# A change to a kernel

A Trainium2 kernel in raw Bass. Each change is traced through the code before it is run; then its result is given, and at the end why.

## The inputs

The reference program's inputs, by name, type and shape:

~~~text
L0_attn_x: float32 [2, 2048, 256]
L0_attn_Wq: float32 [256, 256]
L0_attn_bq: float32 [256]
L0_attn_Wk: float32 [256, 256]
L0_attn_bk: float32 [256]
L0_attn_Wv: float32 [256, 256]
L0_attn_bv: float32 [256]
L0_attn_Wo: float32 [256, 256]
L0_attn_bo: float32 [256]
L0_ffn_gamma_x: float32 [256]
L0_ffn_gamma_slot: float32 [256]
L0_ffn_slot_embeds: float32 [8, 128, 256]
L0_ffn_w1: float32 [256, 1024]
L0_ffn_w2: float32 [1024, 256]
L0_c: float32 [2, 256]
L0_wmod: float32 [256, 1536]
L1_attn_ln_gamma: float32 [256]
L1_attn_ln_beta: float32 [256]
L1_attn_W_in: float32 [256, 1160]
L1_attn_b_in: float32 [1160]
L1_attn_A_log: float32 [8]
L1_attn_D_skip: float32 [8]
L1_attn_dt_bias: float32 [8]
L1_attn_W_out: float32 [512, 256]
L1_attn_b_out: float32 [256]
L1_ffn_gate_w: float32 [16, 256]
L1_ffn_Wg: float32 [16, 512, 256]
L1_ffn_Wu: float32 [16, 512, 256]
L1_ffn_Wd: float32 [16, 256, 512]
L1_ffn_Ws_g: float32 [512, 256]
L1_ffn_Ws_u: float32 [512, 256]
L1_ffn_Ws_d: float32 [256, 512]
L1_c: float32 [2, 256]
L1_wmod: float32 [256, 1536]
~~~

## The kernel

This version passes the check below. Parts that the changes do not touch are left out, as marked.

~~~python
import concourse.bass as bass
from concourse import mybir
from contextlib import ExitStack
F32 = mybir.dt.float32
BF16 = mybir.dt.bfloat16
I32 = mybir.dt.int32
U32 = mybir.dt.uint32
ALU = mybir.AluOpType
FR = mybir.dt.float32r
ACT = mybir.ActivationFunctionType
AX = mybir.AxisListType.X
P = 128
B, T, C = 2, 2048, 256
# ... lines 14 to 16 left out
GT = 4
GW = GT * P
NG = NTB // GT
NMOD = 6
SA, CA, GA, SB, CB, GB = range(NMOD)
# ... lines 22 to 29 left out
    def sb(name, shape, dt=F32):
        return ctx.enter_context(nc.sbuf_tensor(name, shape, dt))
# ... lines 32 to 55 left out
        sb, ps, sem = setup(nc, ctx)
# ... lines 57 to 100 left out
def modulation(nc, m, b, block, ctx, layer):
    sb, ps, sem = setup(nc, ctx)
# ... lines 103 to 107 left out
    names = "rows_ps neg mag sgn sgn2 scaled gated stored".split()
# ... lines 109 to 111 left out
    def _(sp):
        sp.wait_ge(s["gated"], 1)
        sp.wait_ge(s["scaled"], 1)
# ... lines 115 to 136 left out
    def _(dve):
# ... lines 138 to 142 left out
        nc.vector.tensor_scalar_add(scales, scales, 1.0).then_inc(s["scaled"], 1)
# ... lines 144 to 150 left out
        nc.vector.tensor_tensor(gates, mag[:], sgn[:], ALU.mult).then_inc(s["gated"], 1)
# ... lines 152 to 188 left out
    sb, ps, sem = setup(nc, ctx)
# ... lines 190 to 213 left out
def finish_stats(nc, sems, m, n0, n1, eps=LN_EPS):
# ... lines 215 to 218 left out
    def vector():
        dve.tensor_tensor(mean, st[:, :, 1], st[:, :, 4], ALU.add).then_inc(a, 1)
        dve.tensor_tensor(tmp, st[:, :, 1], st[:, :, 4], ALU.subtract).then_inc(a, 1)
# ... lines 222 to 232 left out
def attention_projections(nc, m):
    with ExitStack() as ctx:
        sb, ps, sem = setup(nc, ctx)
# ... lines 236 to 243 left out
        normed, cols_ready, cols_copied, t_ready, t_copied, q_ready, q_copied, k_ready, k_copied, v_ready, v_copied = [
            sem("a_" + n) for n in ("normed", "cols_ready", "cols_copied", "t_ready", "t_copied", "q_ready", "q_copied",
# ... lines 246 to 248 left out
        def _(dve):
            nc.vector.memset(m.v[:, :, C:C + 1], 1.0)
            def normalise(i, b):
                for k in range(GT):
                    t = bass.ds(b * NTB + i * GT + k, 1)
                    nc.vector.tensor_scalar(h[:, b, k, :], m.x[:, t, :].squeeze(1), m.mean[:, t], m.rstd[:, t],
                                            ALU.subtract, ALU.mult).then_inc(normed, 1)
            def group(i, b, last):
                n = i * B + b + 1
                if not last:
                    if not (isinstance(i, int) and i == 0 and b == 0):
                        dve.wait_ge(t_ready, n - 1)
                    normalise(i + b, 1 - b)
                dve.wait_ge(k_ready, n)
                for o in range(CH):
                    ins = nc.vector.tensor_scalar(m.kT[:, o, bass.ds(b * T + i * GW, GW)], pk[:, o, :], m.kb[:, o:o + 1],
                                                  None, ALU.add)
                ins.then_inc(k_copied, 1)
                dve.wait_ge(v_ready, n)
                nc.vector.tensor_tensor(m.v[:, bass.ds(b * NTB + i * GT, GT), 0:C], pv[:], over(m.vrow[:, b], GT),
                                        ALU.add).then_inc(v_copied, 1)
            normalise(0, 0)
            group(0, 0, False)
            group(0, 1, False)
            with dve.Fori(1, NG - 1) as i:
                group(i, 0, False)
                group(i, 1, False)
            group(NG - 1, 0, False)
            group(NG - 1, 1, True)
        @block.scalar
        def _(act):
# ... lines 280 to 282 left out
            def copy_t(i, b):
                act.wait_ge(t_ready, i * B + b + 1)
                for o in range(CH):
                    last = nc.scalar.activation(hT[:, b, o], pT[:, o], ACT.Identity, scale=cols[:, b, CA, o:o + 1],
                                                bias=cols[:, b, SA, o:o + 1])
                last.then_inc(t_copied, 1)
            copy_t(0, 0)
            def group(i, b, last=False):
                act.wait_ge(q_ready, i * B + b + 1)
                for o in range(CH):
                    ins = nc.scalar.activation(m.qT[:, o, bass.ds(b * T + i * GW, GW)], pq[:, o, :], ACT.Identity,
                                               bias=m.qb[:, o:o + 1])
                ins.then_inc(q_copied, 1)
                if not last:
                    copy_t(i + b, 1 - b)
            with act.Fori(0, NG - 1) as i:
                group(i, 0)
                group(i, 1)
            group(NG - 1, 0)
            group(NG - 1, 1, True)
        @block.tensor
        def _(pe):
            def transposes(i, b):
                n = i * B + b + 1
                pe.wait_ge(normed, n * GT)
# ... lines 308 to 311 left out
                last.then_inc(t_ready, 1)
# ... lines 313 to 319 left out
            def group(i, b, last_one=False):
                n = i * B + b + 1
                pe.wait_ge(t_copied, n)
                for dst, wt, free, done in ((pq, m.wq, q_copied, q_ready), (pk, m.wk, k_copied, k_ready)):
                    pe.wait_ge(free, n - 1)
                    for o in range(CH):
                        for k in range(CH):
                            last = nc.tensor.matmul(dst[:, o, :], wt[:, k, o * P:(o + 1) * P], hT[:, b, k, :],
                                                    start=k == 0, stop=k == CH - 1)
                    last.then_inc(done, 1)
                if not last_one:
                    transposes(i + b, 1 - b)
                pe.wait_ge(v_copied, n - 1)
                for j in range(GT):
                    for k in range(CH):
                        last = nc.tensor.matmul(pv[:, j, :], hT[:, b, k, j * P:(j + 1) * P], m.wvo[:, b, k, :],
                                                start=k == 0, stop=k == CH - 1)
                last.then_inc(v_ready, 1)
            with pe.Fori(0, NG - 1) as i:
                group(i, 0)
                group(i, 1)
            group(NG - 1, 0)
            group(NG - 1, 1, True)
def attention(nc, m, w):
    scale = float(C) ** -0.5
    with ExitStack() as ctx:
        sb, ps, sem = setup(nc, ctx)
# ... lines 347 to 354 left out
        q_staged, s_ready, masked, max_done, nmax_done, exp_done, t_ready, t_copied, pv_done, rden_done, x_done = [
            sem("b_" + n) for n in ("q_staged", "s_ready", "masked", "max_done", "nmax_done", "exp_done", "t_ready",
                                    "t_copied", "pv_done", "rden_done", "x_done")]
# ... lines 358 to 364 left out
        first = [max(it - 1, 0) for it in range(NTB)]
        nkeys = [NTB - f for f in first]
        ngroups = [-(-n // GT) for n in nkeys]
        before = [sum(ngroups[:it]) for it in range(NTB + 1)]
# ... lines 369 to 371 left out
        def _(pool):
            with pool.Fori(0, B) as b:
# ... lines 374 to 380 left out
        def _(pe):
            def scores(b, it):
                pe.wait_ge(q_staged, b * NTB + it + 1)
                pe.wait_ge(exp_done, b * NTB + it)
                for g in range(ngroups[it]):
                    w = width(it, g)
                    for k in range(CH):
                        last = nc.tensor.matmul(pS[:, g * GW:g * GW + w], qs[:, it % 2, k, :],
                                                m.kT[:, k, bass.ds(b * T + first[it] * P + g * GW, w)],
                                                start=k == 0, stop=k == CH - 1)
                last.then_inc(s_ready, 1)
            def transposes(b, it, g, n):
# ... lines 393 to 396 left out
                last.then_inc(t_ready, 1)
            def values(b, it, g, n):
                pe.wait_ge(t_copied, b * before[-1] + n + 1)
                for j in range(width(it, g) // P):
                    last = nc.tensor.matmul(pO[:, it % 2, 0:C + 1], pT[:, n % 2, j * P:(j + 1) * P],
                                            m.v[:, bass.ds(b * NTB + first[it] + g * GT + j, 1), :].squeeze(1),
                                            start=g == 0 and j == 0, stop=g * GT + j == nkeys[it] - 1)
                last.then_inc(pv_done, 1)
            with pe.Fori(0, B) as b:
                scores(b, 0)
                for it in range(NTB):
# ... lines 408 to 410 left out
                    pe.wait_ge(x_done, b * NTB + max(it - 1, 0))
# ... lines 412 to 419 left out
        def _(act):
            def exps(b, it):
# ... lines 422 to 426 left out
                nc.scalar.activation(pr[:, it % 2, 0:nkeys[it] * P], pS[:, 0:nkeys[it] * P], ACT.Exp,
                                     bias=nmax[:, it % 2:it % 2 + 1], scale=scale).then_inc(exp_done, 1)
            def copies(b, it):
                for g in range(ngroups[it]):
                    n = before[it] + g
                    act.wait_ge(t_ready, b * before[-1] + n + 1)
# ... lines 433 to 435 left out
            with act.Fori(0, B) as b:
# ... lines 437 to 443 left out
        def _(dve):
            def maxima(b, it):
# ... lines 446 to 451 left out
                nc.vector.tensor_scalar(nmax[:, it % 2:it % 2 + 1], nmax[:, it % 2:it % 2 + 1], -scale, None,
                                        ALU.mult).then_inc(nmax_done, 1)
            def update(b, it):
# ... lines 455 to 459 left out
                nc.vector.scalar_tensor_tensor(out=xt, in0=pO[:, it % 2, 0:C], scalar=r, in1=xt,
                                               op0=ALU.mult, op1=ALU.add).then_inc(x_done, 1)
                dve.wait_ge(x_done, b * NTB + it + 1)
                nc.vector.bn_stats(m.st[:, bass.ds(b * NTB + it, 1), :].squeeze(1), xt)
            with dve.Fori(0, B) as b:
# ... lines 465 to 475 left out
def row_norms(nc, m, ss, clamped, powed, n, value, dve_side):
    if dve_side:
        nc.vector.tensor_scalar(ss, ss, 1e-24, None, ALU.max).then_inc(clamped, 1)
    else:
        nc.gpsimd.wait_ge(clamped, value)
        nc.gpsimd.tensor_tensor(ss, ss, m.neghalf[:, 0:n], ALU.pow).then_inc(powed, 1)
def slot_norms(nc, m, b, block, ctx):
    sb, ps, sem = setup(nc, ctx)
# ... lines 484 to 486 left out
    b.powed, b.gammaed = sem("s_powed"), sem("s_gammaed")
# ... lines 488 to 495 left out
    def _(pool):
        pool.wait_ge(b.half_set, 1)
        row_norms(nc, m, ss[:], clamped, b.powed, E, 1, False)
    @block.vector
    def _(dve):
        dve.wait_ge(squared, E)
        row_norms(nc, m, ss[:], clamped, b.powed, E, 1, True)
        nc.vector.tensor_scalar(b.gamma[:], b.gamma[:], float(C) ** 0.5, None, ALU.mult).then_inc(b.gammaed, 1)
        nc.vector.tensor_scalar(m.gx[:], m.gx[:], float(C) ** 0.5, None, ALU.mult)
def slot_embeddings(nc, m, b, block, ctx):
    sb, ps, sem = setup(nc, ctx)
    pT = ps("s_pT", [P, CH, GW])
    scaled, t_ready, t_copied = sem("s_scaled"), sem("s_t_ready"), sem("s_t_copied")
    @block.vector
    def _(dve):
        dve.wait_ge(b.powed, 1)
        dve.wait_ge(b.gammaed, 1)
        for t in range(E):
            nc.vector.scalar_tensor_tensor(out=b.se[:, t], in0=b.se[:, t], scalar=b.ss[:, t:t + 1], in1=b.gamma[:],
                                           op0=ALU.mult, op1=ALU.mult).then_inc(scaled, 1)
        for a in range(E // GT):
            dve.wait_ge(t_ready, a + 1)
            nc.vector.tensor_copy(m.seT[:, :, a * GW:(a + 1) * GW], pT[:]).then_inc(t_copied, 1)
    @block.tensor
    def _(pe):
        pe.wait_ge(b.shaped, 1)
        for a in range(E // GT):
            pe.wait_ge(scaled, (a + 1) * GT)
# ... lines 524 to 528 left out
            last.then_inc(t_ready, 1)
def soft_mixture(nc, m):
    with ExitStack() as ctx:
        sb, ps, sem = setup(nc, ctx)
# ... lines 533 to 548 left out
        hg = work[:].rearrange("p s (k c) -> p s k c", c=C)[:, :, 0:GT, :]
# ... lines 550 to 552 left out
        names = ("own stat0 stat1 stat2 stat3 stat4 normed scaled shifted squared clamped powed xn_done xT_ready xT_copied "
                 "l_ready max_done nmax_done exp_done raw_done t_ready t_copied_a t_copied_d sl_ready rsum_done sl_scaled "
                 "h_ready h_done y_ready y_done r_ready cmax_done cnmax_done cexp_done pt_ready pt_copied o_ready "
                 "crs_done x_done spread").split()
# ... lines 557 to 577 left out
        def _(pool):
            pool.wait_ge(s["stat2"], 1)
            with pool.Fori(0, B) as b:
                rstd = m.rstd[:, bass.ds(b * NTB, NTB)]
                nc.gpsimd.tensor_tensor(rstd, rstd, m.neghalf[:, 0:NTB], ALU.pow).then_inc(s["stat4"], 1)
                nc.gpsimd.tensor_copy(own, m.mod[:, bass.ds(b, 1), SB:CB + 1, :].squeeze(1)).then_inc(s["own"], 1)
                pool.wait_ge(s["own"], b + 1)
                for g in range(NG):
                    n = b * NG + g + 1
                    hb = hg[:, g % 2]
                    pool.wait_ge(s["scaled"], n)
                    nc.gpsimd.tensor_tensor(hb, hb, over(own[:, 0], GT), ALU.add).then_inc(s["shifted"], 1)
                    row_norms(nc, m, ss[:, g * GT:(g + 1) * GT], s["clamped"], s["powed"], GT, n, False)
        @block.vector
        def _(dve):
            st_vector()
            def normalise(b, g):
                for k in range(GT):
                    t = bass.ds(b * NTB + g * GT + k, 1)
                    nc.vector.tensor_scalar(hg[:, g % 2, k, :], m.x[:, t, :].squeeze(1), m.mean[:, t], m.rstd[:, t],
                                            ALU.subtract, ALU.mult).then_inc(s["normed"], 1)
                dve.wait_ge(s["own"], b + 1)
                dve.wait_ge(s["normed"], (b * NG + g + 1) * GT)
                nc.vector.tensor_tensor(hg[:, g % 2], hg[:, g % 2], over(own[:, 1], GT), ALU.mult).then_inc(s["scaled"], 1)
            def rows(b, g):
                n = b * NG + g + 1
                dve.wait_ge(s["squared"], n * GT)
                row_norms(nc, m, ss[:, g * GT:(g + 1) * GT], s["clamped"], s["powed"], GT, n, True)
                dve.wait_ge(s["powed"], n)
                for k in range(GT):
                    t = g * GT + k
                    nc.vector.scalar_tensor_tensor(out=xn[:, t, :], in0=hg[:, g % 2, k, :], scalar=ss[:, t:t + 1],
# ... lines 610 to 617 left out
            def copy_t(b, key):
                n = at[key]
                dve.wait_ge(s["t_ready"], b * len(seq) + n + 1)
# ... lines 621 to 634 left out
            with dve.Fori(0, B) as b:
                dve.wait_ge(s["o_ready"], b * NTB)
                dve.wait_ge(s["stat4"], b + 1)
# ... lines 638 to 668 left out
                def update(b, t):
# ... lines 670 to 674 left out
                    nc.vector.scalar_tensor_tensor(out=xt, in0=pO[:, t % 2, 0:C], scalar=r, in1=xt,
                                                   op0=ALU.mult, op1=ALU.add).then_inc(s["x_done"], 1)
                    dve.wait_ge(s["x_done"], n)
# ... lines 678 to 691 left out
        def _(act):
            def exps(b, et):
# ... lines 694 to 696 left out
                nc.scalar.activation(work[:, et % 2], pL[:], ACT.Exp, bias=nmax[:, et % 2:et % 2 + 1],
                                     accum_out=esum[:, et % 2:et % 2 + 1]).then_inc(s["exp_done"], 1)
                nc.scalar.copy(raw[:, et, :], pL[:]).then_inc(s["raw_done"], 1)
            def cexps(b, t):
# ... lines 701 to 704 left out
                nc.scalar.activation(pc[:, t % 2], pL[:, t % 2 * NS:(t % 2 + 1) * NS], ACT.Exp,
                                     bias=cmax[:, t % 2:t % 2 + 1], accum_out=csum[:, t % 2:t % 2 + 1]).then_inc(s["cexp_done"], 1)
# ... lines 707 to 709 left out
            with act.Fori(0, B) as b0:
                b = b0
                for g in range(NG):
                    n = b * NG + g + 1
                    act.wait_ge(s["shifted"], n)
                    for k in range(GT):
                        if g or k:
                            act.wait_ge(s["squared"], b * NTB + g * GT + k)
                        nc.scalar.activation(sq, hg[:, g % 2, k, :], ACT.Square,
# ... lines 719 to 725 left out
                for et in range(E):
                    b = fresh(act, b0)
                    for g in range(2):
                        n = at["exp", et, g]
                        act.wait_ge(s["t_ready"], b * len(seq) + n + 1)
# ... lines 731 to 747 left out
        def _(pe):
# ... lines 749 to 758 left out
            def transposes(b, key):
# ... lines 760 to 770 left out
                last.then_inc(s["t_ready"], 1)
# ... lines 772 to 778 left out
            with pe.Fori(0, B) as b0:
                b = b0
                for g in range(NG):
                    pe.wait_ge(s["xn_done"], b * NTB + (g + 1) * GT)
                    if g == 0:
                        pe.wait_ge(s["pt_copied"], b * NTB)
                        pe.wait_ge(s["x_done"], b * NTB)
# ... lines 786 to 801 left out
                    if et + 1 < E:
                        logits(b, et + 1)
                    pe.wait_ge(s["exp_done"], b * E + et + 1)
                    pe.wait_ge(s["sl_scaled"], b * E + max(et - 1, 0))
                    transposes(b, ("exp", et, 0))
                    for g in range(NG):
                        if g + 1 < NG:
                            transposes(b, ("exp", et, g + 1))
                        slots(b, et, g)
                    if et:
                        pe.wait_ge(s["sl_scaled"], b * E + et)
                        transposes(b, ("slots", et - 1, 0))
                pe.wait_ge(s["sl_scaled"], b * E + E)
                transposes(b, ("slots", E - 1, 0))
                b = fresh(pe, b0)
                await_copy(pe, b, len(seq) - 1)
                pe.wait_ge(s["raw_done"], b * E + E)
                for a in range(SH):
                    for j in range(HT):
                        n = b * SH * HT + a * HT + j
                        if a or j >= 4:
                            pe.wait_ge(s["h_done"], n - 3)
                        for k in range(CH):
                            last = nc.tensor.matmul(pL[:, j % 4 * 512:(j % 4 + 1) * 512], m.w1[:, k, j * P:(j + 1) * P],
                                                    slotsT[:, k, a * 512:(a + 1) * 512], start=k == 0, stop=k == CH - 1)
                        last.then_inc(s["h_ready"], 1)
                    pe.wait_ge(s["h_done"], b * SH * HT + (a + 1) * HT)
                    for e in range(4):
                        et = a * 4 + e
                        if et >= 2:
                            pe.wait_ge(s["y_done"], b * E + et - 1)
                        for j in range(HT):
                            last = nc.tensor.matmul(pO[:, et % 2, 0:C], hid[:, j, e * P:(e + 1) * P], m.w2[:, j, :],
                                                    start=j == 0, stop=j == HT - 1)
                        last.then_inc(s["y_ready"], 1)
                def by_token(b, t):
                    pe.wait_ge(s["cexp_done"], b * NTB + max(t - 1, 0))
                    for e in range(E):
                        o = t % 2 * NS + e * P
                        last = nc.tensor.transpose(pL[:, o:o + P], raw[:, e, t * P:(t + 1) * P], m.ident[:])
                    last.then_inc(s["r_ready"], 1)
                def combine(b, t):
                    pe.wait_ge(s["pt_copied"], b * NTB + t + 1)
                    pe.wait_ge(s["x_done"], b * NTB + max(t - 1, 0))
                    for e in range(E):
                        last = nc.tensor.matmul(pO[:, t % 2, 0:C], pcT[:, t % 2, e, :], proc[:, e, :], start=e == 0, stop=e == E - 1)
                    last.then_inc(s["o_ready"], 1)
                b = fresh(pe, b0)
                pe.wait_ge(s["y_done"], b * E + E)
                by_token(b, 0)
                for t in range(NTB):
                    b = fresh(pe, b0)
                    n = b * NTB + t + 1
                    if t + 1 < NTB:
                        by_token(b, t + 1)
                    pe.wait_ge(s["cexp_done"], n)
                    pe.wait_ge(s["pt_copied"], n - 1)
                    for e in range(E):
                        last = nc.tensor.transpose(pT[:, e // 4, e % 4 * P:(e % 4 + 1) * P], pc[:, t % 2, e * P:(e + 1) * P], m.ident[:])
                    last.then_inc(s["pt_ready"], 1)
                    if t:
                        combine(b, t - 1)
                combine(b, NTB - 1)
STATE, HEADS = 64, 8
INNER = 2 * C
HD = INNER // HEADS
PROJ = 2 * INNER + 2 * STATE + HEADS
ZX = 2 * INNER
DT0 = ZX + 2 * STATE
def least(v):
    return max(v, 0) if isinstance(v, int) else v
def state_inputs(nc, m, w):
    with ExitStack() as ctx:
        sb, ps, sem = setup(nc, ctx)
        hg, un = sb("e_hg", [P, B, GT, C]), sb("e_un", [P, B, GT, C])
        ug = sb("e_ug", [P, B, CH, GW])
        gated = sb("e_gated", [P, B, GT, C])
        wdt = sb("e_wdt", [P, CH, HEADS])
        gb = sb("e_gb", [P, 2, CH])
        bout = sb("e_bout", [P, C])
# ... lines 882 to 891 stand in the diff
        block = ctx.enter_context(nc.Block())
        st_vector, st_gpsimd = finish_stats(nc, [s[f"stat{i}"] for i in range(5)], m, 0, NT)
        @block.sync
        def _(sp):
            sp.dma_start(b3[:, 0], w["b_in"][0:DT0].partition_broadcast(3)).then_inc(s["b_in"], 16)
            sp.dma_start(wdt[:], w["W_in"][:, DT0:PROJ].rearrange("(h p) n -> p h n", p=P)).then_inc(s["loaded"], 16)
            sp.dma_start(gb[:], w["ln_cols"]).then_inc(s["loaded"], 16)
            sp.dma_start(bout[:], w["b_out"].partition_broadcast(P)).then_inc(s["loaded"], 16)
            sp.dma_start(bdt[:], w["b_in"][DT0:PROJ].partition_broadcast(P)).then_inc(s["loaded"], 16)
            sp.dma_start(bdt2[:], w["dt_bias"].partition_broadcast(P)).then_inc(s["loaded"], 16)
            sp.dma_start(m.win, w["W_in"][:, 0:DT0].rearrange("(h p) n -> p h n", p=P)).then_inc(s["w_in"], 16)
            sp.dma_start(m.wout[:], w["W_out"].rearrange("(h p) n -> p h n", p=P)).then_inc(s["w_in"], 16)
            with sp.Fori(0, NG) as i:
                for b in range(B):
                    sp.wait_ge(s["t_copied"], i * B + b + 1)
                    sp.dma_start(m.uT[:, :, bass.ds(b * T + i * GW, GW)], ug[:, b]).then_inc(u_out[b], 16)
            for b in range(B):
                sp.wait_ge(u_out[b], 16 * NG)
        def split_bias():
            v = nc.vector
            v.memset(m.ones3[:], 1.0)
            v.wait_ge(s["b_in"], 16)
            for k in range(2):
                v.tensor_copy(m.bb[:, k], b3[:, k]).then_inc(s["b0"], 1)
                v.wait_ge(s["b0"], k + 1)
                v.tensor_tensor(b3[:, k + 1], b3[:, k], m.bb[:, k], ALU.subtract).then_inc(s["b1"], 1)
                v.wait_ge(s["b1"], k + 1)
            i3 = m.ident[0:3, :]
            v.tensor_scalar(b3[:, 0], m.bb[:, 0], i3[:, 0:1], None, ALU.mult).then_inc(s["b2"], 1)
            v.wait_ge(s["b2"], 1)
            v.scalar_tensor_tensor(out=b3[:, 0], in0=m.bb[:, 1], scalar=i3[:, 1:2], in1=b3[:, 0],
                                   op0=ALU.mult, op1=ALU.add).then_inc(s["b3"], 1)
            v.wait_ge(s["b3"], 1)
            v.scalar_tensor_tensor(out=m.bb[:, 0], in0=b3[:, 2], scalar=i3[:, 2:3], in1=b3[:, 0],
                                   op0=ALU.mult, op1=ALU.add)
        def steps(eng, step):
            step(0, 0, 0, first=True)
            step(1, 0, 1)
            with eng.Fori(1, NG - 1) as i:
                step(i * B, i, 0)
                step(i * B + 1, i, 1)
            step(NG * B - 2, NG - 1, 0)
            step(NG * B - 1, NG - 1, 1, last=True)
        @block.gpsimd
        def _(pool):
            st_gpsimd()
            def shift(n, b):
                pool.wait_ge(s["scaled"], n + 1)
                nc.gpsimd.tensor_tensor(hg[:, b], hg[:, b], over(m.mod[:, b, SA, :], GT), ALU.add).then_inc(s["shifted"], 1)
            def step(n, i, b, first=False, last=False):
                if not last:
                    shift(n + 1, 1 - b)
                pool.wait_ge(s["var_done"], n + 1)
                nc.gpsimd.tensor_tensor(rs[:, b], rs[:, b], m.neghalf[:, 0:GT], ALU.pow).then_inc(s["powed"], 1)
                pool.wait_ge(s["kept"], n + 1)
                nc.gpsimd.tensor_tensor(gated[:, b], gated[:, b], over(m.mod[:, b, GA, :], GT), ALU.mult).then_inc(s["gated"], 1)
            shift(0, 0)
            steps(pool, step)
        @block.vector
        def _(dve):
            st_vector()
            split_bias()
            dve.wait_ge(s["stat4"], 1)
            def normalise(n, i, b):
                for k in range(GT):
                    t = bass.ds(b * NTB + i * GT + k, 1)
                    nc.vector.tensor_scalar(hg[:, b, k, :], m.x[:, t, :].squeeze(1), m.mean[:, t], m.rstd[:, t],
                                            ALU.subtract, ALU.mult).then_inc(s["normed"], 1)
                dve.wait_ge(s["normed"], (n + 1) * GT)
                nc.vector.tensor_tensor(hg[:, b], hg[:, b], over(m.mod[:, b, CA, :], GT), ALU.mult).then_inc(s["scaled"], 1)
            def finish(n, i, b):
                xg = m.x[:, bass.ds(b * NTB + i * GT, GT), :]
                dve.wait_ge(s["gated"], n + 1)
                nc.vector.tensor_tensor(xg, xg, gated[:, b], ALU.add).then_inc(s["x_done"], 1)
                dve.wait_ge(s["d_ready"], n + 1)
                nc.vector.tensor_tensor(m.dt[:, bass.ds(b * NTB + i * GT, GT), :],
                                        pd[:, b, 0:GT * HEADS].rearrange("p (t h) -> p t h", h=HEADS),
                                        bdt[:].unsqueeze(1).to_broadcast([P, GT, HEADS]), ALU.add).then_inc(s["d_done"], 1)
            def step(n, i, b, first=False, last=False):
                if not last:
                    if not first:
                        dve.wait_ge(s["kept"], n)
                        dve.wait_ge(s["un_done"], n * GT)
                    normalise(n + 1, i + b, 1 - b)
                dve.wait_ge(s["shifted"], n + 1)
                for k in range(GT):
                    nc.vector.bn_stats(st2[:, b, k, :], hg[:, b, k, :]).then_inc(s["st2"], 1)
                dve.wait_ge(s["st2"], (n + 1) * GT)
                if not (isinstance(n, int) and n < 2):
                    dve.wait_ge(s["x_done"], n - 1)
                nc.vector.tensor_tensor(gated[:, b], hg[:, b], over(bout[:], GT), ALU.add).then_inc(s["kept"], 1)
                for k in range(GT):
                    nc.vector.bn_aggr(mv[:, b, k, :], st2[:, b, k, :]).then_inc(s["mv"], 1)
                dve.wait_ge(s["mv"], (n + 1) * GT)
                nc.vector.tensor_scalar(rs[:, b], mv[:, b, :, 1], LN_EPS, None, ALU.add).then_inc(s["var_done"], 1)
# ... lines 987 to 997 stand in the diff
            dve.wait_ge(s["loaded"], 80)
            nc.vector.tensor_tensor(bdt[:], bdt[:], bdt2[:], ALU.add).then_inc(s["bias"], 1)
            dve.wait_ge(s["bias"], 1)
            steps(dve, step)
# ... lines 1002 to 1024 stand in the diff
            with pe.Fori(0, NG) as i:
                for b in range(B):
                    n = i * B + b + 1
                    pe.wait_ge(s["un_done"], n * GT)
                    for h in range(CH):
                        for k in range(GT):
                            last = nc.tensor.transpose(pT[:, b, h, k * P:(k + 1) * P], un[:, b, k, h * P:(h + 1) * P], m.ident[:])
                    last.then_inc(s["t_ready"], 1)
                    pe.wait_ge(s["t_copied"], n)
                    for k in range(GT):
                        for h in range(CH):
                            last = nc.tensor.matmul(pd[:, b, k * HEADS:(k + 1) * HEADS], ug[:, b, h, k * P:(k + 1) * P],
                                                    wdt[:, h, :], start=h == 0, stop=h == CH - 1)
                    last.then_inc(s["d_ready"], 1)
def decays(nc, m, w):
    with ExitStack() as ctx:
        sb, ps, sem = setup(nc, ctx)
        NC_ = NT * HEADS
        raw = m.dt[:].rearrange("p t h -> p (t h)")
        a, e, u, d, z, l, lw, dA, cum = [sb("f_" + n, [P, NC_]) for n in ("a", "e", "u", "d", "z", "l", "lw", "dA", "cum")]
        neg = sb("f_neg", [P, HEADS])
        cumT = sb("f_cumT", [P, 2, P])
        pc, psf, pt, pT = [ps("f_" + n, [P, 512]) for n in ("pc", "psf", "pt", "pT")]
        names = ("loaded a0 a1 a2 a3 a4 v0 v1 v2 v3 v4 v5 v6 v7 v8 cum_ready cum_copied t_ready t_copied wog wogh").split()
        s = {n: sem("f_" + n) for n in names}
        block = ctx.enter_context(nc.Block())
        dt, wdt, ecum, cums = [m.cs[:, :, k, :] for k in range(4)]
        tiles = lambda t: t.rearrange("p (t h) -> p t h", h=HEADS)
        @block.sync
        def _(sp):
            sp.dma_start(neg[:], w["A_log"].partition_broadcast(P)).then_inc(s["loaded"], 16)
            sp.wait_ge(s["t_copied"], 1)
            sp.dma_start(m.cum_dram.rearrange("(a p) t -> p a t", p=P), cumT[:]).then_inc(s["loaded"], 16)
            sp.wait_ge(s["loaded"], 32)
        @block.scalar
        def _(act):
            nc.scalar.activation(a[:], raw, ACT.Abs).then_inc(s["a0"], 1)
            act.wait_ge(s["a0"], 1)
            nc.scalar.activation(e[:], a[:], ACT.Exp, scale=-1.0).then_inc(s["a1"], 1)
            act.wait_ge(s["loaded"], 16)
            nc.scalar.activation(neg[:], neg[:], ACT.Exp).then_inc(s["a2"], 1)
            act.wait_ge(s["v0"], 1)
            nc.scalar.activation(lw[:], u[:], ACT.Ln).then_inc(s["a3"], 1)
            act.wait_ge(s["wog"], B)
            nc.scalar.copy(m.wogh[:], m.wog).then_inc(s["wogh"], 1)
            act.wait_ge(s["cum_ready"], 1)
            nc.scalar.activation(ecum, tiles(pc[:, 0:NC_]), ACT.Exp)
            nc.scalar.activation(m.etot[:].rearrange("p t h -> p (t h)"), pt[0:STATE, 0:NC_], ACT.Exp)
            nc.scalar.activation(z[:], psf[:, 0:NC_], ACT.Exp).then_inc(s["a4"], 1)
        @block.vector
        def _(dve):
            for b in range(B):
                nc.vector.scalar_tensor_tensor(out=m.wog[:, b], in0=m.wout[:], scalar=0.5, in1=over(m.mod[:, b, GA, :], INNER // P),
                                               op0=ALU.mult, op1=ALU.mult).then_inc(s["wog"], 1)
            dve.wait_ge(s["a1"], 1)
            nc.vector.tensor_scalar_add(u[:], e[:], 1.0).then_inc(s["v0"], 1)
            dve.wait_ge(s["v0"], 1)
            nc.vector.tensor_scalar_add(d[:], u[:], -1.0).then_inc(s["v1"], 1)
            dve.wait_ge(s["v1"], 1)
            nc.vector.tensor_scalar(z[:], d[:], 0.0, None, ALU.is_equal).then_inc(s["v2"], 1)
            dve.wait_ge(s["v2"], 1)
            nc.vector.tensor_tensor(d[:], d[:], z[:], ALU.add).then_inc(s["v3"], 1)
            dve.wait_ge(s["v3"], 1)
            nc.vector.reciprocal(d[:], d[:]).then_inc(s["v4"], 1)
            nc.vector.tensor_tensor(z[:], z[:], e[:], ALU.mult).then_inc(s["v4"], 1)
            dve.wait_ge(s["v4"], 2)
            nc.vector.tensor_tensor(d[:], d[:], e[:], ALU.mult).then_inc(s["v5"], 1)
            dve.wait_ge(s["a3"], 1)
            dve.wait_ge(s["v5"], 1)
            nc.vector.tensor_tensor(l[:], lw[:], d[:], ALU.mult).then_inc(s["v6"], 1)
            dve.wait_ge(s["v6"], 1)
            nc.vector.tensor_tensor(l[:], l[:], z[:], ALU.add).then_inc(s["v6"], 1)
            dve.wait_ge(s["v6"], 2)
            nc.vector.scalar_tensor_tensor(out=dt, in0=tiles(raw), scalar=0.0, in1=tiles(l[:]),
                                           op0=ALU.max, op1=ALU.add).then_inc(s["v7"], 1)
            dve.wait_ge(s["a2"], 1)
            dve.wait_ge(s["v7"], 1)
            nc.vector.scalar_tensor_tensor(out=tiles(dA[:]), in0=dt, scalar=-1.0,
                                           in1=neg[:].unsqueeze(1).to_broadcast([P, NT, HEADS]),
                                           op0=ALU.mult, op1=ALU.mult).then_inc(s["v8"], 1)
            nc.vector.tensor_tensor(m.winl[:], m.win, m.winh[:].bitcast(F32), ALU.subtract)
# ... lines 1106 to 1111 left out
            nc.vector.tensor_tensor(m.wogl[:], m.wog, m.wogh[:].bitcast(F32), ALU.subtract)
            dve.wait_ge(s["t_ready"], 1)
            nc.vector.tensor_copy(cumT[:].rearrange("p a t -> p (a t)"), pT[:, 0:2 * P]).then_inc(s["t_copied"], 1)
        @block.tensor
        def _(pe):
# ... lines 1117 to 1123 left out
            last.then_inc(s["t_ready"], 1)
def state_space(nc, m, w):
    with ExitStack() as ctx:
        sb, ps, sem = setup(nc, ctx)
# ... lines 1128 to 1141 left out
        pz, px, pbc, pbt, py, pi, pst, pyT = [ps("g_p" + n, [P, 512]) for n in ("z", "x", "bc", "bt", "y", "i", "st", "yT")]
        po = pyT[:, 0:C]
        names = ("loaded ip_ready bc_copied xs_copied th_done bt_ready bt_copied g_ready gm_done "
                 "zr_done lcm_done le_done m_done dtx_done xw_done xD_done i_ready st_ready y_ready "
                 "t1_done t2_done y_done hs_done h_done yg_done yT_ready yh_done yl_done o_ready x_done uh_done ul_done "
# ... lines 1147 to 1152 left out
        def jobs(eng, step):
            step(None, (0, 0), (0, 1))
            step((0, 0), (0, 1), (1, 0))
            with eng.Fori(1, NTB - 1) as i:
# ... lines 1157 to 1164 left out
        def after(job):
            i, b = job
            return None if b and isinstance(i, int) and i == NTB - 1 else (i + b, 1 - b)
        @block.sync
        def _(sp):
            sp.dma_start(dskip[:], w["D_skip"].partition_broadcast(P)).then_inc(s["loaded"], 16)
            def stage(i, b):
                n = i * B + b
                t = b * NTB + i
                if not (isinstance(i, int) and i == 0):
# ... lines 1175 to 1184 left out
            with sp.Fori(1, NTB) as i:
# ... lines 1186 to 1188 left out
        def _(pool):
# ... lines 1190 to 1205 left out
            pool.wait_ge(s["loaded"], 16)
# ... lines 1207 to 1214 left out
        def _(act):
            def high(job):
                i, b = job
                n = num(job)
                if not (isinstance(i, int) and i == 0):
                    act.wait_ge(s["ip_ready"], n - 1)
                nc.scalar.copy(uh[:, b], m.uT[:, :, bass.ds((b * NTB + i) * P, P)]).then_inc(s["uh_done"], 1)
            def evacuate(job):
# ... lines 1223 to 1230 left out
                nc.scalar.activation(th[:], pz[:], ACT.Tanh, scale=0.5).then_inc(s["th_done"], 1)
# ... lines 1232 to 1260 left out
        def _(dve):
            nc.vector.memset(H[:], 0.0)
            def low(job):
# ... lines 1264 to 1266 left out
                if not (isinstance(i, int) and i == 0):
                    dve.wait_ge(s["ip_ready"], n - 1)
                nc.vector.tensor_tensor(ul[:, b], m.uT[:, :, bass.ds((b * NTB + i) * P, P)], uh[:, b].bitcast(F32),
                                        ALU.subtract).then_inc(s["ul_done"], 1)
# ... lines 1271 to 1284 left out
            def decay(job):
# ... lines 1286 to 1289 left out
                for h in range(HEADS):
                    nc.vector.tensor_scalar(dd[:, h, :], cumb[:, b, h, :], cs[:, b, 3, h:h + 1], 0.0,
                                            ALU.subtract, ALU.min).then_inc(s["lcm_done"], 1)
            def y_low(job):
                dve.wait_ge(s["yh_done"], num(job) + 1)
                nc.vector.tensor_tensor(yl[:].rearrange("p k t -> p (k t)"), pyT[:],
                                        yh[:].rearrange("p k t -> p (k t)").bitcast(F32), ALU.subtract).then_inc(s["yl_done"], 1)
# ... lines 1297 to 1321 left out
            def finish(job):
# ... lines 1323 to 1327 left out
                nc.vector.tensor_tensor(xt, xt, po, ALU.add).then_inc(s["x_done"], 1)
                dve.wait_ge(s["x_done"], n + 1)
# ... lines 1330 to 1344 left out
        def _(pe):
# ... lines 1346 to 1375 left out
            def step(prev, cur, nxt):
                if nxt:
                    project(nxt)
                if prev:
# ... lines 1380 to 1382 left out
                    pe.wait_ge(s["x_done"], n)
# ... lines 1384 to 1425 left out
def routing_scores(nc, m, w):
    with ExitStack() as ctx:
        sb, ps, sem = setup(nc, ctx)
# ... lines 1429 to 1437 left out
        names = ("loaded stat0 stat1 stat2 stat3 stat4 normed scaled shifted t_ready t_copied g_ready mx_done lg_done ex_done "
# ... lines 1439 to 1443 left out
        def tiles(n):
            first = n % B * NTB + n // B * GT
            return slice(first, first + GT)
        @block.sync
        def _(sp):
            sp.dma_start(gw[:], w["gate_wT"].rearrange("(h p) n -> p h n", p=P)).then_inc(s["loaded"], 16)
# ... lines 1450 to 1458 left out
        def _(pool):
            st_gpsimd()
            for n in range(NJ):
                hb = hx[:, n % NBUF, :, 0:C]
                pool.wait_ge(s["scaled"], n + 1)
                nc.gpsimd.tensor_tensor(hb, hb, over(m.mod[:, n % B, SB, :], GT), ALU.add).then_inc(s["shifted"], 1)
        @block.vector
        def _(dve):
            st_vector()
            dve.wait_ge(s["stat4"], 1)
            def normalise(n):
                if n >= NBUF:
                    dve.wait_ge(rows_out[n % NBUF], n // NBUF * 16)
                for k in range(GT):
                    t = slice(tiles(n).start + k, tiles(n).start + k + 1)
                    nc.vector.tensor_scalar(hx[:, n % NBUF, k, 0:C], m.x[:, t, :].squeeze(1), m.mean[:, t], m.rstd[:, t],
                                            ALU.subtract, ALU.mult).then_inc(s["normed"], 1)
                dve.wait_ge(s["normed"], (n + 1) * GT)
                hb = hx[:, n % NBUF, :, 0:C]
                nc.vector.tensor_tensor(hb, hb, over(m.mod[:, n % B, CB, :], GT), ALU.mult).then_inc(s["scaled"], 1)
            col = lambda t, n: t[:, n % 2].unsqueeze(2).to_broadcast([P, GT, EX])
            def centre(n):
# ... lines 1481 to 1484 left out
                nc.vector.tensor_tensor(lg[:, n % 2], pl, col(mx, n), ALU.subtract).then_inc(s["lg_done"], 1)
# ... lines 1486 to 1511 left out
        def _(act):
            def copy_t(n):
                act.wait_ge(s["t_ready"], n + 1)
# ... lines 1515 to 1524 left out
        def _(pe):
            def transposes(n):
                pe.wait_ge(s["shifted"], n + 1)
# ... lines 1528 to 1532 left out
                last.then_inc(s["t_ready"], 1)
# ... lines 1534 to 1551 left out
            pe.wait_ge(s["loaded"], 16)
# ... lines 1553 to 1560 left out
def shared_and_choice(nc, m, w, out):
    with ExitStack() as ctx:
        sb, ps, sem = setup(nc, ctx)
# ... lines 1564 to 1600 left out
        def groups(eng, group):
            with eng.Fori(0, SEARCHED // B) as i:
                for b in range(B):
                    group(i * B + b, i, b)
            for g in range(SEARCHED // B * B, NJ):
                group(g, g // B, g % B)
        @block.sync
        def _(sp):
            def group(g, i, b):
                sp.wait_ge(s["ob_done"], g + 1)
                sp.dma_start(out.rearrange("(t p) c -> p t c", p=P)[:, bass.ds(b * NTB + i * GT, GT), :],
                             ob[:, b]).then_inc(stored[b], 16)
            groups(sp, group)
# ... lines 1614 to 1631 left out
        def _(act):
            def group(g, i, b):
                for f in range(FT):
                    n = g * FT + f
                    act.wait_ge(s["gu_ready"], n + 1)
                    act.wait_ge(s["hid_done"], n - 1) if (f >= 2) else act.wait_ge(s["hid_done"], g * FT)
                    nc.scalar.activation(act_g[:, f % 2], pg[:, f % 2], ACT.Gelu).then_inc(s["gelu_done"], 1)
                    if isinstance(g, int) and g == NJ - 1:
                        places(f)
            def places(c):
                act.wait_ge(s["R0"], (c + 1) * NTB // CHUNKS * B)
                one = merged(part(R, c)[:, :, :, 1, :])
                nc.scalar.activation(one, one, ACT.Copy, scale=lid[:]).then_inc(s["R1"], 1)
            act.wait_ge(s["io"], 2)
            groups(act, group)
        @block.tensor
        def _(pe):
            def group(g, i, b):
                at = g if isinstance(g, int) else None
                for f in range(FT):
                    n = g * FT + f
                    if f >= 2:
                        pe.wait_ge(s["hid_done"], n - 1)
                    else:
                        pe.wait_ge(s["hid_done"], g * FT)
                    for dst, wt in ((pg, m.wg), (pu, m.wu)):
                        for k in range(CH):
                            last = nc.tensor.matmul(dst[:, f % 2], wt[:, k, f * P:(f + 1) * P],
                                                    m.hT[:, k, bass.ds(b * T + i * GW, GW)], start=k == 0, stop=k == CH - 1)
                    last.then_inc(s["gu_ready"], 1)
                    if at == NJ - 2 and f == 0:
                        by_token()
                    if at == NJ - 1 and f == FT - 1:
                        products()
                pe.wait_ge(s["hid_done"], (g + 1) * FT)
                pe.wait_ge(s["ga_done"], g)
                for t in range(GT):
                    for f in range(FT):
                        last = nc.tensor.matmul(po[:, t], hid[:, b, f, t * P:(t + 1) * P], m.wd[:, f, :],
                                                start=f == 0, stop=f == FT - 1)
                last.then_inc(s["o_ready"], 1)
# ... lines 1673 to 1686 left out
            groups(pe, group)
# ... lines 1688 to 1690 left out
        def _(dve):
# ... lines 1692 to 1762 left out
            def group(g, i, b):
                at = g if isinstance(g, int) else None
                for f in range(FT):
                    n = g * FT + f
                    dve.wait_ge(s["gelu_done"], n + 1)
                    dve.wait_ge(s["o_ready"], g)
                    v.tensor_tensor(hid[:, b, f], act_g[:, f % 2], pu[:, f % 2], ALU.mult).then_inc(s["hid_done"], 1)
                    if at is None or at < SEARCHED:
                        search(g * PER + f)
                    elif at == SEARCHED:
                        choose(f)
                    elif at == NJ - 2 and f == 1:
                        digits()
                    elif at == NJ - 2 and f == 2:
                        upper_table(0)
                    elif at == NJ - 2 and f == 3:
                        lower_table(0)
                    elif at == NJ - 1 and f == 0:
                        lower_table(2)
                    elif at == NJ - 1 and f == 1:
                        upper_table(3)
                    elif at == NJ - 1 and f == 2:
                        lower_table(3)
                if at is None or at < SEARCHED:
                    for j in range(FT, PER):
                        search(g * PER + j)
                if at == NJ - 2:
                    upper_table(1)
                    lower_table(1)
                    upper_table(2)
                if at == NJ - 1:
                    lists()
                dve.wait_ge(s["o_ready"], g + 1)
                if not (isinstance(i, int) and i == 0):
                    dve.wait_ge(stored[b], 16 * i)
                v.tensor_tensor(ob[:, b], po[:], over(m.mod[:, b, GB, :], GT), ALU.mult).then_inc(s["ga_done"], 1)
                dve.wait_ge(s["ga_done"], g + 1)
                v.tensor_tensor(ob[:, b], ob[:, b], m.x[:, bass.ds(b * NTB + i * GT, GT), :], ALU.add).then_inc(s["ob_done"], 1)
            groups(dve, group)
            dve.wait_ge(s["x_ready"], 1)
            v.tensor_copy(m.idx[:], pX)
def experts(nc, m, w, out):
    with ExitStack() as ctx:
        sb, ps, sem = setup(nc, ctx)
# ... lines 1807 to 1817 left out
        names = "t_ready xh_done xl_done wh_done wl_done gu_ready gelu_done hid_done hh_done hl_done o_ready eo_done score_kept".split()
# ... lines 1819 to 1824 left out
        def steps(eng, step):
            step(0, 0)
            step(0, 1)
            with eng.Fori(1, EX // 2 - 1) as i:
# ... lines 1829 to 1832 left out
        def early(i):
            return isinstance(i, int) and i == 0
        @block.sync
        def _(sp):
# ... lines 1837 to 1843 left out
            with sp.Fori(1, EX // 2) as i:
# ... lines 1845 to 1848 left out
        def _(pool):
            def gather(e):
                if e >= 2:
                    pool.wait_ge(s["t_ready"], e - 1)
# ... lines 1853 to 1871 left out
        def _(act):
            def rows_high(i, k):
                act.wait_ge(s["t_ready"], i * 2 + k + 1)
# ... lines 1875 to 1906 left out
        def _(dve):
            def rows_low(i, k):
                dve.wait_ge(s["xh_done"], i * 2 + k + 1)
                nc.vector.tensor_tensor(xl[:, k], pT[:], xh[:, k].bitcast(F32), ALU.subtract).then_inc(s["xl_done"], 1)
                nc.vector.tensor_copy(score[:, k], xe[:, k, :, C:ROW]).then_inc(s["score_kept"], 1)
            def weights_low(i, k, j):
                dve.wait_ge(s["wh_done"], (i * 2 + k) * 3 + j + 1)
                nc.vector.tensor_tensor(wl[:, k, j], wf[:, k, j], wh[:, k, j].bitcast(F32), ALU.subtract).then_inc(s["wl_done"], 1)
            def hidden_low(i, k, f):
                dve.wait_ge(s["hh_done"], (i * 2 + k) * FT + f + 1)
                nc.vector.tensor_tensor(hl[:, k, f], hid[:, f % 2], hh[:, k, f].bitcast(F32), ALU.subtract).then_inc(s["hl_done"], 1)
# ... lines 1918 to 1949 left out
        def _(pe):
            def rows(i, k):
# ... lines 1952 to 1958 left out
                last.then_inc(s["t_ready"], 1)
# ... lines 1960 to 1996 left out
        sb, ps, sem = setup(nc, ctx)
# ... lines 1998 to 2000 left out
        m.upto, m.after, m.ones = sb("upto", [P, P]), sb("after", [P, P]), sb("ones", [P, P])
# ... lines 2002 to 2085 left out
~~~

## The check

Each version is built for the chip and then run in the instruction-level simulator with its race detector on. The run must end, and the outputs must be finite and agree with the reference within bounds. A version can fail by a data race, a semaphore race, a deadlock, NaN or inf, wrong values, a read of memory that it has not written, or a refusal by the build. The simulator fills memory that was never written with NaN and refuses most reads of bytes that still belong to an earlier tile.

## Change 1, to the kernel above

~~~diff
--- before.py
+++ after.py
@@ -882,10 +882,10 @@
         b3 = sb("e_b3", [3, 3, DT0])
         bdt, bdt2 = sb("e_bdt", [P, HEADS]), sb("e_bdt2", [P, HEADS])
         st2, mv = sb("e_st2", [P, B, GT, 6]), sb("e_mv", [P, B, GT, 2])
-        rs = sb("e_rs", [P, B, GT])
+        rs, nm = sb("e_rs", [P, B, GT]), sb("e_nm", [P, B, GT])
         pT = ps("e_pT", [P, 2, CH, GW])
         pd = ps("e_pd", [P, 2, 512])
-        names = ("loaded bias stat0 stat1 stat2 stat3 stat4 normed scaled shifted st2 mv var_done powed un_done kept gated x_done t_ready "
+        names = ("loaded bias stat0 stat1 stat2 stat3 stat4 normed scaled shifted st2 mv var_done powed nm_done un_done kept gated x_done t_ready "
                  "t_copied d_ready d_done b_in w_in b0 b1 b2 b3").split()
         s = {n: sem("e_" + n) for n in names}
         u_out = [sem(f"e_u_out{b}") for b in range(B)]
@@ -987,11 +987,8 @@
                 if not first:
                     finish(n - 1, i - 1 + b, 1 - b)
                 dve.wait_ge(s["powed"], n + 1)
-                if not (isinstance(n, int) and n < 2):
-                    dve.wait_ge(s["t_ready"], n - 1)
-                for k in range(GT):
-                    nc.vector.tensor_scalar(un[:, b, k, :], hg[:, b, k, :], mv[:, b, k, 0:1], rs[:, b, k:k + 1],
-                                            ALU.subtract, ALU.mult).then_inc(s["un_done"], 1)
+                nc.vector.scalar_tensor_tensor(out=nm[:, b], in0=mv[:, b, :, 0], scalar=-1.0, in1=rs[:, b],
+                                               op0=ALU.mult, op1=ALU.mult).then_inc(s["nm_done"], 1)
                 if last:
                     finish(n, i, b)
             normalise(0, 0, 0)
@@ -1002,23 +999,39 @@
         @block.scalar
         def _(act):
             act.wait_ge(s["loaded"], 80)
+            def normalised(i, b):
+                n = i * B + b
+                act.wait_ge(s["nm_done"], n + 1)
+                if not (isinstance(i, int) and i == 0):
+                    act.wait_ge(s["t_ready"], n - 1)
+                for k in range(GT):
+                    nc.scalar.activation(un[:, b, k, :], hg[:, b, k, :], ACT.Identity, scale=rs[:, b, k:k + 1],
+                                         bias=nm[:, b, k:k + 1]).then_inc(s["un_done"], 1)
             def group(i, b):
                 n = i * B + b + 1
                 act.wait_ge(s["t_ready"], n)
-                if not isinstance(i, int):
+                if not (isinstance(i, int) and i == 0):
                     act.wait_ge(u_out[b], 16 * i)
                     act.wait_ge(s["d_ready"], n - 2)
                 for h in range(CH):
                     last = nc.scalar.activation(ug[:, b, h, :], pT[:, b, h, :], ACT.Identity,
                                                 scale=gb[:, 0, h:h + 1], bias=gb[:, 1, h:h + 1])
                 last.then_inc(s["t_copied"], 1)
+            normalised(0, 0)
+            normalised(0, 1)
             group(0, 0)
+            normalised(1, 0)
             group(0, 1)
             act.wait_ge(s["w_in"], 32)
             nc.scalar.copy(m.winh[:], m.win)
-            with act.Fori(1, NG) as i:
+            with act.Fori(1, NG - 1) as i:
+                normalised(i, 1)
                 group(i, 0)
+                normalised(i + 1, 0)
                 group(i, 1)
+            normalised(NG - 1, 1)
+            group(NG - 1, 0)
+            group(NG - 1, 1)
         @block.tensor
         def _(pe):
             pe.wait_ge(s["loaded"], 80)
~~~

### Trace

1. The hunks in order.
   - Hunk 1 adds SBUF tensor `nm` = `e_nm` [128, 2, 4] fp32 and semaphore `nm_done`.
   - Hunk 2 (Vector `step`) drops the `t_ready` wait and the four `un` writes. It adds one `scalar_tensor_tensor` writing `nm[:, b]` = -mean * rstd, which increments `nm_done`. `un_done` no longer comes from Vector.
   - Hunk 3 (Scalar) adds `normalised(i, b)`. It waits on `nm_done` and, for later trips, on `t_ready`, then writes `un[:, b, k]` and increments `un_done`. `group` changes its guard. The issue order becomes normalised(0,0), normalised(0,1), group(0,0), normalised(1,0), group(0,1), the loop over i = 1..2, then normalised(3,1), group(3,0), group(3,1).

2. Constants: P = 128 and T = 2048 give NTB = 16 and GT = 4, so NG = 4. Groups n = i*B + b run 0..7.

3. Space and operands. `nm` costs 2*4*4 = 32 bytes a partition, a small growth. In the new Vector instruction, `in0=mv[:, b, :, 0]` and `in1=rs[:, b]` are both [128, 4] in SBUF starting at partition 0, with immediate -1.0. Two SBUF inputs in one quadrant meet the Trainium skill's VectorE rule. The ACTIVATE has [128, 1] scale and bias operands, which the skill's ScalarE page allows. The arithmetic is rs*h + (-mean*rs), the same value as (h - mean)*rs up to rounding. Nothing is refused here.

4. Are the inputs of `nm` ready? `mv` is written by `bn_aggr` and followed by `dve.wait_ge(s["mv"], (n + 1) * GT)`. `rs` is raised to a power on Pool, and `dve.wait_ge(s["powed"], n + 1)` stands before the new line. Both are closed.

5. Are the reads on Scalar ordered? `act.wait_ge(s["nm_done"], n + 1)` follows Vector's waits on `powed` and `shifted` for the same n, so `rs`, `hg` and `nm` for group n have landed.

6. Can Vector or Pool overwrite slot b too early? At step n (not first, not last), Vector waits for `un_done` >= 4n, which covers groups 0..n-1, before it writes `hg[1-b]`, and later `rs[b]` and `nm[b]`, last read by group n-2. For n = 2 that is 8, so groups 0 and 1 are done. Step 7 is last and skips the wait, but step 6 waited for 24, so groups 0..5 are done, and slot 1 was last read by group 5. `mv[b]` is read by `nm` of n-2, and `un_done` implies that `nm_done`. Pool's shift of group n+1 follows `scaled` n+2, hence the same wait. All of these are ordered.

7. Is `un[b]` overwritten before PE has transposed it? Group n needs `t_ready` >= n-1. For n = 2 that is 1, so group 0 is transposed. Groups 0 and 1 need none. This closes.

8. The removed block took the wait `t_ready` n-1 with it, which guarded only `un`. It now stands on Scalar, where `un` is written.

9. The `group` guard now skips only a literal i of 0. group(3,0) waits for `u_out[0]` >= 48, which is three stores of 16, and `d_ready` >= 7-2 = 5. group(3,1) waits for 48 and 6. The sync loop issues those stores once `t_copied` reaches the earlier counts. The guard itself is consistent.

10. Does the new Scalar order agree with the order in which Vector supplies `nm_done`? Vector `step` runs, after `var_done`: `if not first: finish(n - 1, i - 1 + b, 1 - b)`, then the wait on `powed`, then `nm`. Inside `finish` stands `dve.wait_ge(s["d_ready"], n + 1)`. So `nm` of group n is issued only after `d_ready` >= n.

11. First trips by hand.
    - Vector step(0, 0, 0, first=True): no `finish`. `nm_done` becomes 1.
    - Scalar normalised(0,0): `nm_done` >= 1 is met, and four increments bring `un_done` to 4.
    - Scalar next meets normalised(0,1), n = 1: `act.wait_ge(s["nm_done"], 2)`.
    - PE, i = 0, b = 0: `un_done` >= 4 is met, the transposes bring `t_ready` to 1, then `pe.wait_ge(s["t_copied"], 1)`.
    - Vector step(1, 0, 1): `kept` >= 1 and `un_done` >= 4 are met. normalise(2), the statistics and `var_done` = 2 go through. finish(0, 0, 0) then finds `gated` >= 1 met by Pool, does the x update, and waits for `d_ready` >= 1.

12. Who can release each of these? `d_ready` is incremented only by PE's `pd` matmuls, behind `t_copied` >= 1. `t_copied` is incremented only by Scalar's `group`, and group(0,0) stands in Scalar's program after normalised(0,1). normalised(0,1) waits for `nm_done` 2, which Vector issues after finish(0). The cycle is Scalar on Vector (`nm_done` 2), Vector on PE (`d_ready` 1), PE on Scalar (`t_copied` 1).

13. Could Scalar pass its waiting instruction? The skill describes ScalarE's queue as strict FIFO, and the wait precedes group(0,0) in its one instruction stream. Could Vector reach `nm` before `finish`? The printed context places `finish` first, and one queue in order gives no bypass. Could `d_ready` be incremented elsewhere? The names are local to this kernel part, and the printed PE loop holds the only increment.

14. Did the old code have this cycle? `un` of group 1 also came after finish(0), but Scalar then had group(0,0) first, waiting only for `t_ready` 1, so `t_copied` 1 did not depend on group 1.

15. The same knot recurs later. normalised(1,0) needs `nm_done` 3, hence finish(1) and `d_ready` 2, hence group(0,1), which comes after it. In a middle trip i = 2, normalised(2,1) needs `nm_done` 6, hence `d_ready` 5, hence group(2,0), which comes later. At the end, normalised(3,1) needs `d_ready` 7, from group(3,0), which comes after it.

16. Weighing. Steps 4 to 9 leave no race or unwritten read before the stall. The circular wait of steps 11 and 12 does not depend on timing and is met at group 1 on every schedule. The forecast is that `state_inputs` stops, with Scalar, Vector and PE waiting on one another.

Verdict before the run: it deadlocks (chance of passing: 2 in 100).

### Result

The version deadlocked.

~~~text
DeadlockException: Deadlock detected!
simulate(): machine quiescent with 46 timeline(s) still parked — deadlock:
  core 0 I-13709: parked on SemWait { wait: SyncWait { sync_type: semaphore, id: 120, ant_name: Some("e_t_copied"), wait_mode: sem_ge_reg, wait_value: None, wait_reg: Some("SP_tmp_8082") }, receive_overhead_ns: 0 }
  core 0 I-8134: parked on SemWait { wait: SyncWait { sync_type: semaphore, id: 108, ant_name: Some("e_scaled"), wait_mode: sem_ge_reg, wait_value: None, wait_reg: Some("Pool_tmp_8131") }, receive_overhead_ns: 35 }
  core 0 I-8242: parked on SemWait { wait: SyncWait { sync_type: semaphore, id: 121, ant_name: Some("e_d_ready"), wait_mode: sem_ge_imm, wait_value: Some(1), wait_reg: None }, receive_overhead_ns: 7 }
  core 0 I-8533: parked on SemWait { wait: SyncWait { sync_type: semaphore, id: 114, ant_name: Some("e_nm_done"), wait_mode: sem_ge_imm, wait_value: Some(2), wait_reg: None }, receive_overhead_ns: 8 }
[cut]
~~~

## Trying a fix

Steps 10 to 12 found this. The message's `e_nm_done` wait for 2 is Scalar's `normalised(0, 1)`; its `e_d_ready` wait for 1 is Vector's `finish(0, 0, 0)`, ahead of that increment. A repair must issue `nm` before `finish`, on which it does not depend.

~~~diff
--- before.py
+++ after.py
@@ -985,9 +985,9 @@
                 dve.wait_ge(s["mv"], (n + 1) * GT)
                 nc.vector.tensor_scalar(rs[:, b], mv[:, b, :, 1], LN_EPS, None, ALU.add).then_inc(s["var_done"], 1)
-                if not first:
-                    finish(n - 1, i - 1 + b, 1 - b)
                 dve.wait_ge(s["powed"], n + 1)
                 nc.vector.scalar_tensor_tensor(out=nm[:, b], in0=mv[:, b, :, 0], scalar=-1.0, in1=rs[:, b],
                                                op0=ALU.mult, op1=ALU.mult).then_inc(s["nm_done"], 1)
+                if not first:
+                    finish(n - 1, i - 1 + b, 1 - b)
                 if last:
                     finish(n, i, b)
~~~

`nm` of group n now needs only `d_ready` n-1, whose `t_copied` comes from a Scalar group already issued before `normalised` of n. Pool's `powed` needs nothing from `finish(n - 1)`. The new risk is `pd`, which PE overwrites without a `d_done` wait: `finish(n - 2)` still precedes `nm` of n on Vector, and `un_done` carries that order to PE. Rounding is the remaining small risk, so a pass is likely. Chance of passing: 90 in 100.

The patched version passed the check.

The pass confirms that with `nm` issued ahead of `finish` all eight groups run to the end with values within bounds; the patched version was not run on a chip. It cures the fault and keeps the change whole. It gives up one overlap: `finish(n - 1)` could run while Pool raised `rs` of group n, and now waits behind `powed`. The sentence before the patch that a repair must issue `nm` before `finish` is too strict. Putting Scalar's group n-1 before `normalised` of group n would also open the circle, since `d_ready` n would then not depend on `nm` of group n. That version was not run.

## Why change 1 failed

The deciding rule comes from the code: each engine's stream runs in order, and the waits form a circle. In the kernel before the change, Scalar began with `group(0, 0)`, which needed only `t_ready` 1, so the same `finish` was harmless. A chip would hang too: the skill pages give ScalarE and VectorE strict FIFO queues, and no other printed line raises these semaphores.

The trace in hindsight. The forecast was right, and by the real cause. Steps 10 and 12 decided it, and they hold. Recounted, step 9's 48, 5 and 6 and step 6's 24 agree with the code. Step 11's first trips also account for Pool: it gets past `shift(2)` and parks in its loop on a register value of `e_scaled`, as printed. The result settles that group 1 is where it stops. The later knots in step 15 were never reached, so no run shows them. The failing run could not test the orders of steps 4 to 8 for the later groups. The patched version ran through those groups with the race detector on and passed, which supports them with `nm` in its new place.

To carry over. When a stage moves to another engine with lookahead, follow each new wait back through everything its producer must issue first, and check that none of it needs work that the waiting engine issues later.
